# A change to a kernel

A Trainium2 kernel in raw Bass for eight cores. Each change is traced through the code before it is run; then its result is given, and at the end why.

## The inputs

From the reference program:

~~~python
kernel_name = 'mk_flamingo_gated_d2_seqx_r4_b06db5'
~~~

The reference program's inputs, by name, type and shape, before any split over the cores:

~~~text
x: float32 [16, 128, 256]
ctx_1024: float32 [16, 128, 256]
g_xattn: float32 [2]
g_ffn: float32 [2]
L0_xattn_W_Q: float32 [256, 1024]
L0_xattn_W_K: float32 [256, 1024]
L0_xattn_W_V: float32 [256, 1024]
L0_xattn_W_O: float32 [1024, 256]
L0_ffn_gate_w: float32 [32, 256]
L0_ffn_gate_up_w: float32 [32, 256, 256]
L0_ffn_down_w: float32 [32, 256, 128]
L1_xattn_Wq: float32 [256, 256]
L1_xattn_bq: float32 [256]
L1_xattn_Wk: float32 [256, 256]
L1_xattn_bk: float32 [256]
L1_xattn_Wv: float32 [256, 256]
L1_xattn_bv: float32 [256]
L1_ffn_router_w: float32 [4, 256]
L1_ffn_rn_g: float32 [256]
L1_ffn_rn_b: float32 [256]
L1_ffn_w1: float32 [4, 256, 512]
L1_ffn_ln_g: float32 [4, 512]
L1_ffn_ln_b: float32 [4, 512]
L1_ffn_w2: float32 [4, 512, 256]
L1_ffn_on_g: float32 [256]
L1_ffn_on_b: float32 [256]
~~~

## The kernel

This version passes the check below. Parts that the changes do not touch are left out, as marked.

~~~python
import itertools
from contextlib import ExitStack
import concourse.bass as bass
from concourse import mybir
F32 = mybir.dt.float32
F32R = mybir.dt.float32r
ALU = mybir.AluOpType
ACT = mybir.ActivationFunctionType
AX_X = mybir.AxisListType.X
CORES = 8
P = 128
D = 256
KC = D // P
SEQS, SEQ = 16, 128
TILES = SEQS // CORES
TOK = TILES * SEQ
# ... lines 17 to 21 left out
UC = UH // 2
EXPERTS, TOPK, XD = 32, 8, 128
UP = KC * 2 * XD
EW = UP + D
PAIRS = EXPERTS // 2
RAW_SLOTS = 3
SPLIT_SLOTS = 8
WK_PARTS, WQ_PARTS = ((0, 1), (1, 2), (2, 4), (4, 6), (6, 8)), ((0, 2), (2, 4), (4, 6), (6, 8))
WQ_POOL = 2
H_SLOTS = 3
# ... lines 32 to 41 stand in the diff
UNITS_H = [(0, 0), (1, 0), (0, 1), (1, 1)] + [(e, t) for e in range(2, E1) for t in range(TILES)]
UNIT_NO = {unit: i for i, unit in enumerate(UNITS_H)}
NORMS = ([("A", 2)] + [(f"{n}{t}", 1) for n in "BC" for t in range(TILES)] + [("H00", 1), ("H10", 1), ("R", 2)]
         + [(f"H{e}{t}", 1) for e, t in UNITS_H[2:]] + [(f"O{t}", 1) for t in range(TILES)])
NORM_NO = {name: n for n, (name, _) in enumerate(NORMS)}
COLUMNS = [norm for norm in NORMS if norm[0] != "R"] + [("R", 2)]
NORM_AT = {name: sum(k for _, k in COLUMNS[:n]) for n, (name, _) in enumerate(COLUMNS)}
NORM_TILES = sum(k for _, k in NORMS)
NARROW = ("g", "gate", "router", "bq", "bk", "rn_g", "rn_b", "ln_g", "ln_b")
# ... lines 51 to 57 stand in the diff
    with ExitStack() as stack:
        half_lines = itertools.count()
        def sb(name, shape, dt=F32, where=stack):
            return where.enter_context(nc.sbuf_tensor(name, shape, dt))
        def pair(name, shape, where=stack):
            return [sb(f"{name}_hi", shape, F32R, where), sb(f"{name}_lo", shape, F32R, where)]
        def half_line(where=stack):
            where.enter_context(nc.sbuf_tensor(f"half_line{next(half_lines)}", [P, 16], F32))
        def bank(name):
            return stack.enter_context(nc.psum_tensor(name, [P, 512], F32))
        def sems(names):
            return [stack.enter_context(nc.semaphore(n)) for n in names.split()]
        x = sb("x", [P, TILES, D])
        xn = sb("xn", [P, TILES, D])
# ... lines 72 to 74 left out
        xbT = pair("xbT", [P, KC, TOK])
# ... lines 76 to 82 left out
        half_line()
        ckT, cmT = sb("ckT", [P, KC, TOK]), sb("cmT", [P, KC, TOK])
        bq_wide = sb("bq_wide", [P, KC, P])
# ... lines 86 to 94 stand in the diff
        dstats, dmv = sb("dstats", [P, TILES, 6]), sb("dmv", [P, TILES, 2])
        eps_h, cmean = sb("eps_h", [P, TILES]), sb("cmean", [P, TILES])
        ones, warm = sb("ones", [P, P]), sb("warm", [P, 2])
        small = sb("small", [P, sum(SMALL.values())])
        vec, at = {}, 0
        for n, size in SMALL.items():
            vec[n], at = small[:, at:at + size], at + size
        graw = vec["g"]
        gate_raw = vec["gate"].rearrange("p (k e) -> p k e", k=KC)
        router = vec["router"].rearrange("p (k e) -> p k e", k=KC)
        stats, mv = sb("stats", [P, NORM_TILES, 6]), sb("mv", [P, NORM_TILES, 2])
        ve, rstd, shift = (sb(n, [P, NORM_TILES]) for n in ("ve", "rstd", "shift"))
        neghalf = sb("neghalf", [P, TILES])
        neg, sums, rinv = (sb(n, [P, UNITS, UC, 2]) for n in ("neg", "sums", "rinv"))
# ... lines 109 to 115 stand in the diff
        dlog, dex, drest, dtop = (sb(n, [P, TILES, 8]) for n in ("dlog", "dex", "drest", "dtop"))
        dw = sb("dw", [P, TILES, E1])
        with ExitStack() as a:
            w = {n: sb(n, [P, CH, KC, P], F32, a) for n in ("wk", "wq")} | {"wv": sb("wv", [P, KC, HD], F32, a)}
            wo = sb("wo", [P, CH, D], F32, a)
            kT, qT = (sb(n, [P, CH, TOK], F32, a) for n in ("kT", "qT"))
# ... lines 122 to 136 left out
        with ExitStack() as d:
            wd_raw = {n: sb(f"{n}_raw", [P, E1, KC * H1], F32, d) for n in ("w1", "w2")}
            w1 = pair("w1", [P, E1, KC * H1], d)
            z = sb("z", [P, 2, TILES, H1], F32, d)
            a32 = sb("a32", [P, 4, 2, TOK], F32, d)
            oacc, xb, oz, out = (sb(n, [P, TILES, D], F32, d) for n in ("oacc", "xb", "oz", "outs"))
# ... lines 143 to 145 left out
        with ExitStack() as b:
# ... lines 147 to 150 left out
            hx = pair("hx", [P, H_SLOTS, TOK], b)
        with ExitStack() as over_moe:
            sb("under_raw", [P, RAW_SLOTS, 2, EW], F32, over_moe)
            under = SPLIT_SLOTS * EW - KC * HD
            sb("under_hi", [P, under], F32, over_moe)
            wq_hi = sb("wq_hi", [P, CH, KC, P], F32R, over_moe)
            sb("under_lo", [P, under], F32, over_moe)
# ... lines 158 to 164 stand in the diff
            xcT = sb("xcT", [P, KC, TOK], F32, c)
            cp, cpT, bqk = (sb(n, [P, TILES, P], F32, c) for n in ("cp", "cpT", "bqk"))
            stack.push(c.pop_all())
        ring = [bank(f"ring{n}") for n in range(2)]
        sc = [bank(f"sc{n}") for n in range(4)]
        py = [bank(f"py{n}") for n in range(2)]
        x_in, wo_in, ak_in, av_in, aq_in, small_in, rows_in, w1_in, w2_in, out_done = sems(
            "x_in wo_in ak_in av_in aq_in small_in rows_in w1_in w2_in out_done")
        ctx_in, wv_in = sems("ctx_in0 ctx_in1"), sems("wv_in0 wv_in1")
        wk_in, wq_in = (sems(" ".join(f"{n}_in{c}" for c, _ in parts)) for n, parts in (("wk", WK_PARTS), ("wq", WQ_PARTS)))
        moe_in = sems(" ".join(f"moe_in{n}" for n in range(RAW_SLOTS)))
        const_done, tg_done, job_done, warm_done = sems("const_done tg_done job_done warm_done")
        st_done, mv_done, ve_done, rstd_done, shift_done, xn_done = sems("st_done mv_done ve_done rstd_done shift_done xn_done")
        ctx_hi, ctx_lo, xa_turned, xa_hi, wv_high, wv_split, wo_high, wo_split, c_hi, c_lo = sems(
            "ctx_high ctx_split xa_turned xa_hi wv_high wv_split wo_high wo_split c_high c_split")
        o_hi = sems("o_hi0 o_hi1 o_hi2 o_hi3")
        wq_high, wq_split = (sems(" ".join(f"{n}{c}" for c, _ in WQ_PARTS)) for n in ("wq_high", "wq_split"))
        kq_out, xa_out, s_done, neg_done, exp_done, rinv_done, vs_done, pv_done, o_out, o_done, xa_upd = sems(
            "kq_out xa_out s_done neg_done exp_done rinv_done vs_done pv_done o_out o_done xa_upd")
        xb_turned, xb_hi, xb_lo, gate_hi, gate_lo, blog_done, bsilu_done, b_step, share_done = sems(
            "xb_turned xb_hi xb_lo gate_hi gate_lo blog_done bsilu_done b_step share_done")
        whi_done, wlo_done, g_done, u_done, silu_done, h32_done, hhi_done, hlo_done, down_done = sems(
            "whi_done wlo_done g_done u_done silu_done h32_done hhi_done hlo_done down_done")
        y_done = sems("y_done0 y_done1")
        ckm_out, cv_done, cv_out, bq_done, xc_out, cs_done, cneg_done, cexp_done, cinv_done, cm_done, bv_done, cp_out, cu_done, xc_upd = sems(
# ... lines 190 to 205 stand in the diff
        taken |= {f"Z{e}{h}": (a32_done, 4 * e + 2 * h + 2) for e in range(E1) for h in range(2)}
        def bank_of(name):
            return ring[job_no[name] % 2]
        def done_value(name):
            return job_no[name] + 1
        def at_tile(t):
            return slice(t * P, t * P + P)
        def attended_bank(u):
            return sc[0] if u == UNITS - 1 else py[0]
        def second_bank(e, t):
            return sc[0][:, 0:D] if (e, t) == (E1 - 1, 1) else py[e % 2][:, t * D:t * D + D]
        def hidden_bank(i):
            return sc[(i + 2) % 4]
        def h_bank(e):
            return sc[2 + e % 2][:, TOK:2 * TOK]
        def down_bank(e, t):
# ... lines 222 to 228 stand in the diff
            for name, parts, sem in (("wk", WK_PARTS, wk_in), ("wq", WQ_PARTS, wq_in)):
                for n, ((c0, c1), landed) in enumerate(zip(parts, sem)):
                    sp.dma_start(w[name][:, c0:c1, :, :], dram[f"{name}{n}"]).then_inc(landed, 16)
# ... lines 232 to 242 left out
            for p in range(PAIRS):
# ... lines 244 to 248 left out
                if p in W1_AFTER:
                    e = W1_AFTER.index(p)
                    sp.dma_start(wd_raw["w1"][:, e, :], dram["w1"][e, :, :]).then_inc(w1_in, 16)
            for e in range(E1):
                sp.dma_start(wd_raw["w2"][:, e, :], dram["w2"][e, :, :]).then_inc(w2_in, 16)
            for t in range(TILES):
                sp.wait_ge(out_ready, t + 1)
# ... lines 256 to 258 left out
        def _(pool):
            pool.memset(ones[:, :], 1.0).then_inc(const_done, 1)
# ... lines 261 to 267 stand in the diff
                pool.wait_ge(ve_done, NORM_NO[name] + 1)
                n, k = NORM_AT[name], dict(NORMS)[name]
                pool.tensor_tensor(rstd[:, n:n + k], ve[:, n:n + k], neghalf[:, 0:k], ALU.pow).then_inc(rstd_done, 1)
            def weights_lo(e):
                pool.wait_ge(whi_done, e + 1)
                s = e % SPLIT_SLOTS
                if e == SPLIT_SLOTS - 3:
                    pool.wait_ge(job_done, done_value("V3"))
                pool.tensor_tensor(moe[1][:, s, :], moe_raw[:, e // 2 % RAW_SLOTS, e % 2, :], moe[0][:, s, :].bitcast(F32),
                                   ALU.subtract).then_inc(wlo_done, 1)
            def dense_lo(e):
                pool.wait_ge(wd_hi, e + 1)
                pool.tensor_tensor(w1[1][:, e, :], wd_raw["w1"][:, e, :], w1[0][:, e, :].bitcast(F32), ALU.subtract).then_inc(wd_lo, 1)
# ... lines 281 to 285 left out
            for half in range(2):
                pool.wait_ge(wv_high, half + 1)
                for k in range(KC):
                    at = (slice(None), k, slice(half * 512, half * 512 + 512))
                    pool.tensor_tensor(wv[1][at], w["wv"][at], wv[0][at].bitcast(F32), ALU.subtract).then_inc(wv_split, 1)
            for c in range(0, CH, 2):
                pool.wait_ge(wo_high, c // UC + 1)
                at = (slice(None), slice(c, c + 2))
                pool.tensor_tensor(wo_parts[1][at], wo[at], wo_parts[0][at].bitcast(F32), ALU.subtract).then_inc(wo_split, 1)
            for n, name in enumerate(("ak", "av")):
                pool.wait_ge(c_hi, n + 1)
                parts = (ak, av)[n]
                pool.tensor_tensor(parts[1][:, :, :], cw[name][:, :, :], parts[0][:, :, :].bitcast(F32), ALU.subtract).then_inc(c_lo, 1)
            for t in range(TILES):
# ... lines 300 to 302 left out
                pool.wait_ge(xn_done, NORM_AT[f"B{t}"] + 1)
            for e in range(2 * TILES, EXPERTS):
# ... lines 305 to 320 stand in the diff
                act.dma_start(ctxT[:, k, :], dram[f"ctxT{k}"]).then_inc(ctx_in[k], 16)
            def weights_hi(e):
# ... lines 323 to 325 left out
                act.activation(moe[0][:, e % SPLIT_SLOTS, :], moe_raw[:, e // 2 % RAW_SLOTS, e % 2, :], ACT.Copy).then_inc(whi_done, 1)
            def exps(u, halves=range(2)):
                b, c0 = unit(u)
                act.wait_ge(neg_done, u + 1)
                for j in halves:
                    for c in range(UC):
                        ins = act.activation(probs[:, b, 2 * (c0 + c) + j, :], sc[2 * (u % 2) + j][:, at_tile(c)], ACT.Exp,
                                             bias=neg[:, u, c, j:j + 1], accum_out=sums[:, u, c, j:j + 1])
# ... lines 334 to 347 left out
            def attended_hi(u):
                b, c0 = unit(u)
                act.wait_ge(pv_done, u + 1)
                act.activation(oT_parts[0][:, c0:c0 + UC, at_tile(b)], attended_bank(u)[:, :].rearrange("p (c n) -> p c n", c=UC),
                               ACT.Copy).then_inc(o_hi[u], 1)
            def c_weights_hi(parts, name, landed):
                act.wait_ge(landed, 16)
                act.activation(parts[0][:, :, :], cw[name][:, :, :], ACT.Copy).then_inc(c_hi, 1)
# ... lines 356 to 360 left out
            act.activation(xaT[0][:, :, :], sc[0][:, :].rearrange("p (k n) -> p k n", k=KC), ACT.Copy).then_inc(xa_hi, 1)
# ... lines 362 to 365 left out
            queries_out(0)
            queries_out(1)
# ... lines 368 to 374 stand in the diff
            c_weights_hi(ak, "ak", ak_in)
            exps(1)
# ... lines 377 to 388 left out
            act.activation(vec["bv"], vec["bv"], ACT.Copy, scale=tg[:, 1:2]).then_inc(bv_done, 1)
# ... lines 390 to 409 left out
            for e in range(EXPERTS):
# ... lines 411 to 413 left out
                act.activation(silu[:, e % 2, :], sc[e % 2][:, 0:TOK], ACT.Silu).then_inc(silu_done, 1)
                if e == 0:
                    weights_hi(SPLIT_SLOTS - 2)
                    act.wait_ge(blog_done, 1)
                    act.activation(below[:, :, :], blog[:, :, :], ACT.Silu).then_inc(bsilu_done, 1)
                    act.activation(above[:, :, :], blog[:, :, :], ACT.Silu, scale=minus_one[:, 0:1]).then_inc(bsilu_done, 1)
                if e == 1:
                    weights_hi(SPLIT_SLOTS - 1)
                if e >= 2 and e + SPLIT_SLOTS - 2 < EXPERTS:
# ... lines 423 to 426 left out
                act.activation(hx[0][:, e % H_SLOTS, :], h_bank(e), ACT.Copy).then_inc(hhi_done, 1)
                if 0 <= e - DENSE_FROM < E1:
# ... lines 429 to 435 stand in the diff
                    act.activation(w2[0][:, n, :], wd_raw["w2"][:, n, :], ACT.Copy).then_inc(w2_hi, 1)
            act.activation(warm[:, 1:2], neghalf[:, 0:1], ACT.Exp).then_inc(warm_done, 1)
            def x_c(t):
                act.wait_ge(job_done, done_value(f"XC{t}"))
                act.activation(xcT[:, :, at_tile(t)], bank_of(f"XC{t}")[:, 0:D].rearrange("p (k n) -> p k n", k=KC),
                               ACT.Copy).then_inc(xc_out, 1)
# ... lines 442 to 445 left out
            def c_turned(t):
                act.wait_ge(job_done, done_value(f"CP{t}"))
                act.activation(cpT[:, t, :], bank_of(f"CP{t}")[:, 0:P], ACT.Copy).then_inc(cp_out, 1)
            def fold(n):
                act.activation(vec[n], vec[n], ACT.Copy, scale=tg[:, 3:4]).then_inc(fold_done, 1)
# ... lines 451 to 462 left out
            def normalise(i):
                e, t = UNITS_H[i]
                at = NORM_AT[f"H{e}{t}"]
# ... lines 466 to 468 left out
                act.activation(z[:, e % 2, t, :], hidden_bank(i)[:, :], ACT.Identity, scale=rstd[:, at:at + 1],
                               bias=shift[:, at:at + 1]).then_inc(z_done, 1)
            def relu(e):
                for h in range(2):
                    name, n = f"Z{e}{h}", 2 * e + h
                    act.wait_ge(job_done, done_value(name))
                    if n >= 4:
                        act.wait_ge(ax_lo, n - 3)
                    for c in range(2):
                        k = e * HC1 + 2 * h + c
                        act.activation(a32[:, n % 4, c, :], bank_of(name)[:, c * TOK:c * TOK + TOK], ACT.Relu,
                                       scale=vec["ln_g"][:, k:k + 1], bias=vec["ln_b"][:, k:k + 1]).then_inc(a32_done, 1)
            for i in range(2 * TILES):
                normalise(i)
            act.wait_ge(dlog_done, 1)
            act.activation(dex[:, :, 0:E1], dlog[:, :, 0:E1], ACT.Exp).then_inc(dex_done, 1)
# ... lines 485 to 487 left out
            normalise(5)
            relu(2)
# ... lines 490 to 495 stand in the diff
                n, k = NORM_AT[name], dict(NORMS)[name]
                for t in range(k):
                    if ready is not None:
                        dve.wait_ge(*ready(t))
                    dve.bn_stats(stats[:, n + t, :], src(t)).then_inc(st_done, 1)
            def reduced(name, eps=EPS_LN):
                n, k = NORM_AT[name], dict(NORMS)[name]
                for t in range(k):
                    dve.wait_ge(st_done, n + t + 1)
                    dve.bn_aggr(mv[:, n + t, :], stats[:, n + t, :]).then_inc(mv_done, 1)
                dve.wait_ge(mv_done, n + k)
                dve.tensor_scalar(ve[:, n:n + k], mv[:, n:n + k, 1], eps, None, ALU.add).then_inc(ve_done, 1)
            def moments(name, src, ready=None):
                measured(name, src, ready)
                reduced(name)
# ... lines 511 to 530 left out
            dve.tensor_tensor(xaT[1][:, :, :], sc[0][:, :].rearrange("p (k n) -> p k n", k=KC), xaT[0][:, :, :].bitcast(F32),
                              ALU.subtract).then_inc(xa_out, 1)
# ... lines 533 to 537 left out
            for half in range(2):
                dve.wait_ge(wv_in[half], 16)
                at = (slice(None), slice(None), slice(half * 512, half * 512 + 512))
                dve.tensor_copy(wv[0][at], w["wv"][at]).then_inc(wv_high, 1)
            def small_weights():
                dve.wait_ge(small_in, 16)
                for n, by in enumerate(("rn_g", "rn_b")):
                    dve.tensor_tensor(rscaled[:, :, n, :], router, vec[by].unsqueeze(2).broadcast_to([P, KC, E1]), ALU.mult
                                      ).then_inc(rscaled_done, 1)
# ... lines 547 to 555 stand in the diff
                at = (slice(None), slice(half * UC, half * UC + UC))
                dve.tensor_copy(wo_parts[0][at], wo[at]).then_inc(wo_high, 1)
            def minus_max(u):
                dve.wait_ge(s_done, u + 1)
                for j in range(2):
                    ins = dve.tensor_reduce(neg[:, u, :, j], sc[2 * (u % 2) + j][:, :].rearrange("p (c n) -> p c n", c=UC), AX_X,
                                            ALU.max, negate=True)
                ins.then_inc(neg_done, 1)
            def scale_values(u):
                b, c0 = unit(u)
                dve.wait_ge(exp_done, u + 1)
                dve.reciprocal(rinv[:, u, :, :], sums[:, u, :, :]).then_inc(rinv_done, 1)
                dve.wait_ge(rinv_done, u + 1)
                dve.wait_ge(job_done, done_value(f"V{u}"))
                at = slice(c0 * P, (c0 + UC) * P)
# ... lines 571 to 573 left out
            def attended_out(u):
                b, c0 = unit(u)
                at = (slice(None), slice(c0, c0 + UC), at_tile(b))
                values = attended_bank(u)[:, :].rearrange("p (c n) -> p c n", c=UC)
                dve.wait_ge(o_hi[u], 1)
                dve.tensor_tensor(oT_parts[1][at], values, oT_parts[0][at].bitcast(F32), ALU.subtract).then_inc(o_out, 1)
            def add_attention(b):
                dve.wait_ge(o_done, b + 1)
                dve.scalar_tensor_tensor(x[:, b, :], py[1][:, b * D:b * D + D], tg[:, 0:1], x[:, b, :],
                                         ALU.mult, ALU.add).then_inc(xa_upd, 1)
# ... lines 584 to 586 left out
            def x_b_lo(t):
                x_lo("XB", py[0][:, t * D:t * D + D].rearrange("p (k n) -> p k n", k=KC), t, xb_hi, xb_lo, xbT)
            minus_max(0)
            small_weights()
            out_weights_hi(0)
            minus_max(1)
            scale_values(0)
# ... lines 594 to 600 stand in the diff
            dve.wait_ge(aq_in, 16)
            for k in range(KC):
                dve.bn_stats(astats[:, k, :], aq[:, k, :]).then_inc(ast_done, 1)
            for k in range(KC):
                dve.wait_ge(ast_done, k + 1)
                dve.bn_aggr(amv[:, k, :], astats[:, k, :]).then_inc(amv_done, 1)
# ... lines 607 to 609 left out
            for k in range(KC):
                dve.tensor_scalar(aq[:, k, :], aq[:, k, :], amv[:, k, 0:1], None, ALU.subtract).then_inc(aq_centred, 1)
# ... lines 612 to 614 left out
            attended_out(2)
            x_b(0)
            attended_out(3)
# ... lines 618 to 625 stand in the diff
                                     vec["bv"].unsqueeze(1).broadcast_to([P, TILES, D]), ALU.mult, ALU.add).then_inc(cv_out, 1)
            dve.wait_ge(cv_out, 1)
            for t in range(TILES):
                dve.bn_stats(vstats[:, t, :], cv[:, t, 0:D]).then_inc(vst_done, 1)
            x_b_lo(1)
            def values_mean():
                for t in range(TILES):
                    dve.wait_ge(vst_done, t + 1)
                    dve.bn_aggr(vmv[:, t, :], vstats[:, t, :]).then_inc(vmv_done, 1)
            def values_centred(t):
                dve.wait_ge(vmv_done, TILES)
                dve.tensor_scalar(cv[:, t, 0:D], cv[:, t, 0:D], vmv[:, t, 0:1], None, ALU.subtract).then_inc(cv_centred, 1)
# ... lines 638 to 640 left out
            def step(ins, sem=b_step):
                steps[0] += 1
                ins.then_inc(sem, 1)
                dve.wait_ge(sem, steps[0])
            def over(a, n):
# ... lines 646 to 654 stand in the diff
                step(dve.scalar_tensor_tensor(bex, below[:, :, :], -1.0, above[:, :, :], ALU.mult, ALU.mult))
                for t in range(TILES):
                    ins = dve.max(btop[:, t, :], bex[:, t, :])
                step(ins)
                for t in range(TILES):
                    ins = dve.match_replace(brest[:, t, :], btop[:, t, :], bex[:, t, :], -1.0)
                step(ins)
# ... lines 662 to 664 left out
            def shares():
                step(dve.scalar_tensor_tensor(chosen, brest[:, :, :], 0.0, bex, ALU.is_lt, ALU.mult))
                dve.scalar_tensor_tensor(share[:, :, :], chosen, tg[:, 2:3], over(binv, EXPERTS), ALU.mult, ALU.mult).then_inc(share_done, 1)
# ... lines 668 to 701 left out
            def centred_c(t):
                dve.tensor_scalar(xn[:, t, :], x[:, t, :], mv[:, NORM_AT[f"C{t}"], 0:1], None, ALU.subtract).then_inc(xc_centred, 1)
# ... lines 704 to 753 left out
            add_expert(EXPERTS - 1, 0)
            measured_c(0)
            reduced("C0")
            add_expert(EXPERTS - 3, 1)
            add_expert(EXPERTS - 2, 1)
            scores_c(0)
            add_expert(EXPERTS - 1, 1)
# ... lines 761 to 769 stand in the diff
            mean_c(0)
            over_sum_c(1)
# ... lines 772 to 784 left out
            hidden_measured(3)
            hidden_shift(2)
# ... lines 787 to 801 stand in the diff
            step(ins, d_step)
            step(dve.memset(dtop[:, :, 2:8], -5.0), d_step)
            for t in range(TILES):
                ins = dve.match_replace(drest[:, t, :], dtop[:, t, :], dex[:, t, :], -1.0)
            step(ins, d_step)
            step(dve.tensor_reduce(dz[:, :], dex[:, :, 0:E1], AX_X, ALU.add), d_step)
            step(dve.tensor_reduce(dtop2[:, :], dtop[:, :, 0:2], AX_X, ALU.add), d_step)
# ... lines 809 to 812 left out
            def add_second(e, tiles=range(TILES)):
                for t in tiles:
                    dve.wait_ge(second_done, 2 * e + (t + 1 if e == E1 - 1 else 2))
# ... lines 816 to 820 left out
                    else:
                        ins = dve.scalar_tensor_tensor(oacc[:, t, :], y, dw[:, t, e:e + 1], oacc[:, t, :], ALU.mult, ALU.add)
                    ins.then_inc(oacc_done, 1)
            def hidden_split(e):
                for n in (2 * e, 2 * e + 1):
                    s = n % 4
                    dve.wait_ge(a32_done, 2 * n + 2)
                    if n >= 4:
                        dve.wait_ge(second_done, n - 3)
                    dve.tensor_copy(ax[0][:, s, :, :], a32[:, s, :, :]).then_inc(ax_hi, 1)
                    dve.wait_ge(ax_hi, n + 1)
                    dve.tensor_tensor(ax[1][:, s, :, :], a32[:, s, :, :], ax[0][:, s, :, :].bitcast(F32), ALU.subtract).then_inc(ax_lo, 1)
# ... lines 833 to 844 left out
            hidden_reduced(7)
            add_second(0)
# ... lines 847 to 867 stand in the diff
            last_moments(0)
            centred(0)
# ... lines 870 to 874 left out
        def _(pe):
            def turn(name):
                n = job_no[name]
                if n >= 2:
                    pe.wait_ge(*taken[RING_JOBS[n - 2]])
                return bank_of(name)
            def product32(out, stationary, moving, chunks):
                for k in range(chunks):
                    ins = pe.matmul(out, stationary(k), moving(k), start=k == 0, stop=k == chunks - 1)
                return ins
            def product(out, stationary, moving, chunks):
                for k in range(chunks):
# ... lines 887 to 892 stand in the diff
                    pe.matmul(sc[bank][:, 0:P], ones[:, :], ones[:, :], start=True, stop=True)
            def transposed(name, src, t):
                out = turn(name)
                for k in range(KC):
                    ins = pe.transpose(out[:, at_tile(k)], src[:, t, k * P:k * P + P], ident[:, :])
                ins.then_inc(job_done, 1)
            pe.wait_ge(const_done, 1)
# ... lines 900 to 999 left out
            ins.then_inc(job_done, 1)
# ... lines 1001 to 1003 left out
            pe.wait_ge(c_lo, 2)
            pe.wait_ge(exp_done, UNITS)
# ... lines 1006 to 1021 stand in the diff
                if c == 0:
                    pe.wait_ge(aq_centred, KC)
                    pe.wait_ge(ckm_out, KC)
                ins = product32(sc[3][:, c * TOK:c * TOK + TOK], lambda k: aq[:, k, c * P:c * P + P], lambda k: ckT[:, k, :], KC)
# ... lines 1026 to 1031 left out
            def gate_up(e):
                pe.wait_ge(wlo_done, e + 1)
                s = e % SPLIT_SLOTS
                for half, out, sem in ((0, sc[e % 2], g_done), (1, sc[2 + e % 2], u_done)):
# ... lines 1036 to 1043 left out
                    product(out[:, 0:TOK], lambda p, k: moe[p][:, s, (2 * k + half) * XD:(2 * k + half) * XD + XD],
                            lambda q, k: xbT[q][:, k, :], KC).then_inc(sem, 1)
# ... lines 1046 to 1055 left out
            def down(e):
                s = e % SPLIT_SLOTS
                pe.wait_ge(hlo_done, e + 1)
                if e >= 4:
# ... lines 1060 to 1066 stand in the diff
                    if e == EXPERTS - 1 and t:
                        for done in y_done:
                            pe.wait_ge(done, e - 2)
                    product(down_bank(e, t), lambda p, _: hx[p][:, e % H_SLOTS, at_tile(t)],
                            lambda q, _: moe[q][:, s, UP:EW], 1).then_inc(down_done, 1)
            for e in range(EXPERTS):
# ... lines 1073 to 1078 left out
            pe.wait_ge(silu_done, EXPERTS - 1)
            for t in range(TILES):
                product32(sc[0][:, (t + 1) * P:(t + 2) * P], lambda k: bq_wide[:, k, :], lambda k: ckT[:, k, at_tile(t)], KC).then_inc(bq_keys, 1)
# ... lines 1082 to 1085 left out
            def c_scores(t):
                pe.wait_ge(ckm_out, KC + 1)
                pe.wait_ge(xc_out, t + 1)
                product32(sc[t][:, 0:P], lambda k: xcT[:, k, at_tile(t)], lambda k: cmT[:, k, at_tile(t)], KC).then_inc(cs_done, 1)
            def c_turned(t):
                out = turn(f"CP{t}")
                pe.wait_ge(cexp_done, t + 1)
                pe.transpose(out[:, 0:P], cp[:, t, :], ident[:, :]).then_inc(job_done, 1)
            def c_values(t):
                pe.wait_ge(cp_out, t + 1)
                pe.wait_ge(cv_centred, TILES + 1)
                pe.matmul(py[t][:, 0:D + 1], cpT[:, t, :], cv[:, t, 0:D + 1], start=True, stop=True).then_inc(cu_done, 1)
            def x_d(t):
                pe.wait_ge(xc_upd, t + 1)
                transposed(f"XD{t}", xn, t)
            keep_warm(1)
# ... lines 1102 to 1108 stand in the diff
            c_scores(1)
            x_d(0)
            keep_warm(1)
            c_turned(1)
            def hidden_part(i, k):
                e, t = UNITS_H[i]
# ... lines 1115 to 1120 stand in the diff
                    ins = pe.matmul(hidden_bank(i)[:, :], xdT[p][:, k, at_tile(t)], w1[q][:, e, k * H1:k * H1 + H1],
                                    start=k == 0 and n == 0, stop=k == KC - 1 and n == 2)
                if k == KC - 1:
                    ins.then_inc(hid_done, 1)
# ... lines 1125 to 1127 left out
            def turned(e):
                for h in range(2):
                    out = turn(f"Z{e}{h}")
                    for t in range(TILES):
                        pe.wait_ge(z_done, UNIT_NO[e, t] + 1)
                        for c in range(2):
                            at = (2 * h + c) * P
                            ins = pe.transpose(out[:, c * TOK + t * P:c * TOK + t * P + P], z[:, e % 2, t, at:at + P], ident[:, :])
                    ins.then_inc(job_done, 1)
            def second(e):
                if e >= 2:
                    pe.wait_ge(oacc_done, TILES * (e - 1))
                if e == 1:
                    pe.wait_ge(dlogits_done, TILES)
                for c in range(HC1):
                    n = 2 * e + c // 2
                    if c % 2 == 0:
                        pe.wait_ge(ax_lo, n + 1)
                    if c == 0:
                        pe.wait_ge(w2_lo, e + 1)
                    for t in range(TILES):
                        for k, (p, q) in enumerate(PASSES):
                            ins = pe.matmul(second_bank(e, t), ax[p][:, n % 4, c % 2, at_tile(t)], w2[q][:, e, c * D:c * D + D],
                                            start=c == 0 and t == 0 and k == 0, stop=c == HC1 - 1 and k == len(PASSES) - 1,
                                            skip_group_check=True)
                    if c % 2:
                        ins.then_inc(second_done, 1)
# ... lines 1155 to 1166 stand in the diff
            hidden_part(0, 1)
            x_d(1)
            for i in range(1, 2 * TILES):
                hidden(i)
# ... lines 1171 to 1177 stand in the diff
            hidden(5)
            turned(1)
# ... lines 1180 to 1225 left out
    for core in range(CORES):
# ... lines 1227 to 1236 left out
~~~

## The check

Each version is built for the chip and then run in the instruction-level simulator with its race detector on. The run must end, and the outputs must be finite and agree with the reference within bounds. A version can fail by a data race, a semaphore race, a deadlock, NaN or inf, wrong values, a read of memory that it has not written, or a refusal by the build. The simulator fills memory that was never written with NaN and refuses most reads of bytes that still belong to an earlier tile.

## Change 1, to the kernel above

~~~diff
--- before.py
+++ after.py
@@ -32,10 +32,10 @@
 XA_AT = CH - 4
 DENSE_FROM = 22
 SECOND_FROM = 27
+THIRD_AFTER = ("H00", "H01", "H11")
 W1_AFTER = (6, 8, 10, 12)
 E1, H1 = 4, 512
 HC1 = H1 // P
-E2S = E1 - 1
 EPS_LN = 1e-5
 EPS_GATE = 1e-8
 PASSES = ((0, 0), (0, 1), (1, 0))
@@ -51,7 +51,7 @@
 SMALL = {"g": 4, "gate": KC * EXPERTS, "router": KC * E1, "bq": KC, "bk": KC, "rn_g": KC, "rn_b": KC,
          "ln_g": E1 * HC1, "ln_b": E1 * HC1, "bv": D, "on_g": D, "on_b": D}
 RING_JOBS = ([f"K{i}" for i in range(CH // 2)] + [f"Q{i}" for i in range(CH // 2)] + [f"V{n}" for n in range(4)]
-             + ["CK", "RS", "LG"]
+             + ["CK", "LG"]
              + ["XC0", "CP0", "XC1", "XD0", "CP1", "XD1"]
              + [f"Z{e}{h}" for e in range(E1) for h in range(2)])
 def program(nc, dram):
@@ -86,9 +86,11 @@
         cv = sb("cv", [P, TILES, D + 16])
         ident = sb("ident", [P, P])
         tg = sb("tg", [P, 4])
-        gate = pair("gate", [P, KC, EXPERTS])
+        gate = sb("gate", [P, KC, 2, EXPERTS], F32R)
         rscaled, rsums = sb("rscaled", [P, KC, 2, E1]), sb("rsums", [P, E1])
-        rg = pair("rg", [P, KC, E1])
+        rg = sb("rg", [P, KC, 2, E1], F32R)
+        blogits, rlogits = sb("blogits", [P, TILES, EXPERTS]), sb("rlogits", [P, TILES, E1])
+        sb("spare_line", [P, 24])
         dlogits = sb("dlogits", [P, TILES, E1])
         astats, amv = sb("astats", [P, KC, 6]), sb("amv", [P, KC, 2])
         vstats, vmv = sb("vstats", [P, TILES, 6]), sb("vmv", [P, TILES, 2])
@@ -109,7 +111,7 @@
         bneg, btotal, binv = (sb(n, [P, TILES]) for n in ("bneg", "btotal", "binv"))
         blog, brest, share = (sb(n, [P, TILES, EXPERTS]) for n in ("blog", "brest", "share"))
         below, above = (sb(n, [P, TILES, EXPERTS]) for n in ("below", "above"))
-        minus_one = sb("minus_one", [P, 1])
+        minus_one, eps_ln, root = sb("minus_one", [P, 1]), sb("eps_ln", [P, 1]), sb("root", [P, TILES])
         btop = sb("btop", [P, TILES, TOPK])
         cneg, csums, cinv = (sb(n, [P, TILES]) for n in ("cneg", "csums", "cinv"))
         dneg, dz, dtop2, dden, dinv = (sb(n, [P, TILES]) for n in ("dneg", "dz", "dtop2", "dden", "dinv"))
@@ -158,7 +160,7 @@
             wv_hi = sb("wv_hi", [P, KC, HD], F32R, over_moe)
         wq, wv = [wq_hi, wq_lo], [wv_hi, wv_lo]
         with ExitStack() as c:
-            w2 = pair("w2", [P, E2S, HC1 * D], c)
+            w2 = pair("w2", [P, E1, HC1 * D], c)
             half_line(c)
             xdT = pair("xdT", [P, KC, TOK], c)
             ax = pair("ax", [P, 4, 2, TOK], c)
@@ -190,16 +192,16 @@
             "ckm_out cv_done cv_out bq_done xc_out cs_done cneg_done cexp_done cinv_done cm_done bv_done cp_out cu_done xc_upd")
         ast_done, amv_done, aq_centred, vst_done, vmv_done, cv_centred, xc_centred, cscaled_done, cmean_done, bq_keys, bqk_out, dst_done, dmv_done, eps_done = sems(
             "ast_done amv_done aq_centred vst_done vmv_done cv_centred xc_centred cscaled_done cmean_done bq_keys bqk_out dst_done dmv_done eps_done")
-        wd_hi, wd_lo, xd_hi, xd_lo, rscaled_done, rg_hi, rg_lo, rsum_done, logits_done, dlogits_done, dlog_done, dex_done, d_step = sems(
-            "wd_hi wd_lo xd_hi xd_lo rscaled_done rg_hi rg_lo rsum_done logits_done dlogits_done dlog_done dex_done d_step")
-        w2_hi, w2_lo, ax_hi, ax_lo, hid_done, z_done, a32_done, second_done, oacc_done, fold_done, oz_done, xb_done, out_ready = sems(
-            "w2_high w2_split ax_high ax_split hid_done z_done a32_done second_done oacc_done fold_done oz_done xb_done out_ready")
+        wd_hi, wd_lo, xd_hi, xd_lo, rscaled_done, rg_hi, rg_lo, rsums_done, rsum_done, logits_done, rlogits_done, dlogits_done, dlog_done, dex_done, d_step = sems(
+            "wd_hi wd_lo xd_hi xd_lo rscaled_done rg_hi rg_lo rsums_done rsum_done logits_done rlogits_done dlogits_done dlog_done dex_done d_step")
+        w2_hi, w2_lo, ax_hi, ax_lo, hid_done, z_done, a32_done, second_done, oacc_done, fold_done, oz_done, xb_done, root_done, rroot_done, out_ready = sems(
+            "w2_high w2_split ax_high ax_split hid_done z_done a32_done second_done oacc_done fold_done oz_done xb_done root_done rroot_done out_ready")
         job_no = {name: n for n, name in enumerate(RING_JOBS)}
         routed = ring[job_no["LG"] % 2]
-        bex, chosen = (routed[:, n * TILES * EXPERTS:(n + 1) * TILES * EXPERTS].rearrange("p (t e) -> p t e", e=EXPERTS) for n in (1, 2))
+        bex, chosen = (routed[:, n * TILES * EXPERTS:(n + 1) * TILES * EXPERTS].rearrange("p (t e) -> p t e", e=EXPERTS) for n in (2, 3))
         taken = {f"K{i}": (kq_out, i + 1) for i in range(CH // 2)} | {f"Q{i}": (kq_out, CH // 2 + i + 1) for i in range(CH // 2)}
         taken |= {f"V{n}": (vs_done, n + 1) for n in range(4)}
-        taken |= {"CK": (ckm_out, KC), "RS": (rsum_done, 1), "LG": (blog_done, 1)}
+        taken |= {"CK": (ckm_out, KC), "LG": (blog_done, 1)}
         for t in range(TILES):
             taken |= {f"XC{t}": (xc_out, t + 1), f"CP{t}": (cp_out, t + 1),
                       f"XD{t}": (xd_lo, t + 1)}
@@ -222,7 +224,7 @@
             return (*py, *ring)[(e + t * (e == EXPERTS - 1)) % 4][:, t * D:t * D + D]
         def unit(u):
             return u * UH // HEADS, u * UC % CH
-        CONSTS = 5
+        CONSTS = 6
         block = stack.enter_context(nc.Block())
         @block.sync
         def _(sp):
@@ -261,7 +263,8 @@
             pool.memset(ident[:, :], 0.0).then_inc(const_done, 1)
             pool.memset(neghalf[:, :], -0.5).then_inc(const_done, 1)
             pool.memset(minus_one[:, :], -1.0).then_inc(const_done, 1)
-            pool.wait_ge(const_done, 4)
+            pool.memset(eps_ln[:, :], EPS_LN).then_inc(const_done, 1)
+            pool.wait_ge(const_done, 5)
             pool.affine_select(out=ident[:, :], in_=ident[:, :], compare_op=ALU.not_equal, fill=1.0, base=0,
                                pattern=[[-1, P]], channel_multiplier=1).then_inc(const_done, 1)
             def rsqrt(name):
@@ -305,16 +308,22 @@
                 weights_lo(e)
             for e in range(E1):
                 dense_lo(e)
-            def second_lo(e):
+            def second_lo(e, quarter=None):
                 pool.wait_ge(w2_hi, e + 1)
-                pool.tensor_tensor(w2[1][:, e, :], wd_raw["w2"][:, e, :], w2[0][:, e, :].bitcast(F32), ALU.subtract).then_inc(w2_lo, 1)
+                n = HC1 * D // 4
+                at = slice(None) if quarter is None else slice(quarter * n, quarter * n + n)
+                pool.tensor_tensor(w2[1][:, e, at], wd_raw["w2"][:, e, at], w2[0][:, e, at].bitcast(F32), ALU.subtract).then_inc(w2_lo, 1)
             pool.wait_ge(down_done, TILES * (EXPERTS - SPLIT_SLOTS + 3))
             second_lo(0)
-            for name, _ in NORMS[NORM_NO["C0"]:]:
+            for name, _ in NORMS[NORM_NO["C0"]:NORM_NO["O0"]]:
                 rsqrt(name)
                 if name == "C1":
+                    pool.wait_ge(xc_centred, TILES)
                     second_lo(1)
                     second_lo(2)
+                    second_lo(3, 0)
+                if name in THIRD_AFTER:
+                    second_lo(3, THIRD_AFTER.index(name) + 1)
         @block.scalar
         def _(act):
             for k in range(KC):
@@ -368,7 +377,7 @@
             act.wait_ge(small_in, 16)
             act.activation(tg[:, :], graw, ACT.Tanh).then_inc(tg_done, 1)
             act.wait_ge(tg_done, 1)
-            act.activation(gate[0][:, :, :], gate_raw, ACT.Copy).then_inc(gate_hi, 1)
+            act.activation(gate[:, :, 0, :], gate_raw, ACT.Copy).then_inc(gate_hi, 1)
             queries_out(2)
             queries_out(3)
             exps(0)
@@ -429,7 +438,7 @@
                     n = e - DENSE_FROM
                     act.wait_ge(w1_in, 16 * E1)
                     act.activation(w1[0][:, n, :], wd_raw["w1"][:, n, :], ACT.Copy).then_inc(wd_hi, 1)
-                if 0 <= e - SECOND_FROM < E2S:
+                if 0 <= e - SECOND_FROM < E1:
                     n = e - SECOND_FROM
                     act.wait_ge(w2_in, 16 * E1)
                     act.wait_ge(wlo_done, EXPERTS)
@@ -490,6 +499,13 @@
             normalise(6)
             normalise(7)
             relu(3)
+            def last_root(t):
+                n = NORM_AT[f"O{t}"]
+                act.wait_ge(mv_done, n + 1)
+                act.activation(root[:, t:t + 1], mv[:, n, 1:2], ACT.Sqrt, bias=eps_ln[:, 0:1]).then_inc(root_done, 1)
+            act.activation(warm[:, 1:2], ones[:, 0:1], ACT.Sqrt).then_inc(warm_done, 1)
+            for t in range(TILES):
+                last_root(t)
         @block.vector
         def _(dve):
             def measured(name, src, ready=None):
@@ -547,9 +563,9 @@
                 dve.tensor_scalar(bq_wide[:, :, :], vec["bq"].unsqueeze(2).broadcast_to([P, KC, P]), D ** -0.5, None, ALU.mult
                                   ).then_inc(bq_done, 1)
                 dve.wait_ge(rscaled_done, 2)
-                dve.tensor_copy(rg[0][:, :, :], rscaled[:, :, 0, :]).then_inc(rg_hi, 1)
+                dve.tensor_copy(rg[:, :, 0, :], rscaled[:, :, 0, :]).then_inc(rg_hi, 1)
                 dve.wait_ge(rg_hi, 1)
-                dve.tensor_tensor(rg[1][:, :, :], rscaled[:, :, 0, :], rg[0][:, :, :].bitcast(F32), ALU.subtract).then_inc(rg_lo, 1)
+                dve.tensor_tensor(rg[:, :, 1, :], rscaled[:, :, 0, :], rg[:, :, 0, :].bitcast(F32), ALU.subtract).then_inc(rg_lo, 1)
             def out_weights_hi(half):
                 dve.wait_ge(wo_in, 16)
                 dve.wait_ge(job_done, done_value(f"K{CH // 2 - 1}"))
@@ -594,7 +610,7 @@
             out_weights_hi(1)
             minus_max(2)
             dve.wait_ge(gate_hi, 1)
-            dve.tensor_tensor(gate[1][:, :, :], gate_raw, gate[0][:, :, :].bitcast(F32), ALU.subtract).then_inc(gate_lo, 1)
+            dve.tensor_tensor(gate[:, :, 1, :], gate_raw, gate[:, :, 0, :].bitcast(F32), ALU.subtract).then_inc(gate_lo, 1)
             scale_values(1)
             attended_out(0)
             minus_max(3)
@@ -618,8 +634,6 @@
             x_b_lo(0)
             add_attention(1)
             x_b(1)
-            dve.wait_ge(job_done, done_value("RS"))
-            dve.tensor_copy(rsums[:, :], bank_of("RS")[:, 0:E1]).then_inc(rsum_done, 1)
             dve.wait_ge(cv_done, 1)
             dve.wait_ge(bv_done, 1)
             dve.scalar_tensor_tensor(cv[:, :, 0:D], sc[1][:, :].rearrange("p (t n) -> p t n", t=TILES), tg[:, 1:2],
@@ -646,9 +660,10 @@
                 return a[:, :].unsqueeze(2).broadcast_to([P, TILES, n])
             def routing():
                 dve.wait_ge(job_done, done_value("LG"))
-                logits = bank_of("LG")[:, 0:TILES * EXPERTS].rearrange("p (t e) -> p t e", e=EXPERTS)
-                step(dve.tensor_reduce(bneg[:, :], logits, AX_X, ALU.max, negate=True))
-                dve.scalar_tensor_tensor(blog[:, :, :], logits, -1.0, over(bneg, EXPERTS), ALU.add, ALU.add).then_inc(blog_done, 1)
+                halves_of = bank_of("LG")[:, 0:2 * TILES * EXPERTS].rearrange("p (t h e) -> p t e h", h=2, e=EXPERTS)
+                step(dve.tensor_reduce(blogits[:, :, :], halves_of, AX_X, ALU.add))
+                step(dve.tensor_reduce(bneg[:, :], blogits[:, :, :], AX_X, ALU.max, negate=True))
+                dve.scalar_tensor_tensor(blog[:, :, :], blogits[:, :, :], -1.0, over(bneg, EXPERTS), ALU.add, ALU.add).then_inc(blog_done, 1)
             def largest():
                 dve.wait_ge(bsilu_done, 2)
                 step(dve.reciprocal(above[:, :, :], above[:, :, :]))
@@ -761,9 +776,11 @@
             measured_c(1)
             reduced("C1")
             centred_c(0)
+            centred_c(1)
             over_sum_c(0)
+            dve.wait_ge(rsums_done, 1)
+            dve.tensor_copy(rsums[:, :], sc[3][:, TOK:TOK + E1]).then_inc(rsum_done, 1)
             add_c(0)
-            centred_c(1)
             scores_c(1)
             x_d_lo(0)
             moments_d(0)
@@ -787,15 +804,22 @@
             hidden_reduced(3)
             dve.wait_ge(rstd_done, NORM_NO["R"] + 1)
             dve.wait_ge(logits_done, 1)
+            dve.tensor_reduce(rlogits[:, :, :], py[1][:, 0:2 * TILES * E1].rearrange("p (t h e) -> p t e h", h=2, e=E1), AX_X, ALU.add
+                              ).then_inc(rlogits_done, 1)
+            dve.wait_ge(rlogits_done, 1)
             dve.wait_ge(rsum_done, 1)
             for t in range(TILES):
-                dve.scalar_tensor_tensor(dlogits[:, t, :], py[1][:, t * E1:t * E1 + E1], rstd[:, r + t:r + t + 1],
+                dve.scalar_tensor_tensor(dlogits[:, t, :], rlogits[:, t, :], rstd[:, r + t:r + t + 1],
                                          rsums[:, :], ALU.mult, ALU.add).then_inc(dlogits_done, 1)
             hidden_shift(3)
             dve.wait_ge(dlogits_done, TILES)
             steps[0] = 1
             step(dve.tensor_reduce(dneg[:, :], dlogits[:, :, :], AX_X, ALU.max, negate=True), d_step)
             dve.tensor_tensor(dlog[:, :, 0:E1], dlogits[:, :, :], over(dneg, E1), ALU.add).then_inc(dlog_done, 1)
+            dve.wait_ge(fold_done, 2)
+            dve.wait_ge(cmean_done, TILES)
+            for t in range(TILES):
+                dve.scalar_tensor_tensor(xb[:, t, :], xn[:, t, :], cmean[:, t:t + 1], vec["on_b"], ALU.add, ALU.add).then_inc(xb_done, 1)
             dve.wait_ge(dex_done, 1)
             for t in range(TILES):
                 ins = dve.max(dtop[:, t, :], dex[:, t, :])
@@ -847,21 +871,24 @@
             hidden_shift(7)
             hidden_split(2)
             add_second(1)
-            dve.wait_ge(fold_done, 2)
-            dve.wait_ge(cmean_done, TILES)
-            for t in range(TILES):
-                dve.scalar_tensor_tensor(xb[:, t, :], xn[:, t, :], cmean[:, t:t + 1], vec["on_b"], ALU.add, ALU.add).then_inc(xb_done, 1)
+            hidden_split(3)
             add_second(2)
             def last_moments(t):
                 add_second(E1 - 1, (t,))
-                moments(f"O{t}", lambda _: oacc[:, t, :], lambda _: (oacc_done, TILES * (E1 - 1) + t + 1))
+                measured(f"O{t}", lambda _: oacc[:, t, :], lambda _: (oacc_done, TILES * (E1 - 1) + t + 1))
+                n = NORM_AT[f"O{t}"]
+                dve.wait_ge(st_done, n + 1)
+                dve.bn_aggr(mv[:, n, :], stats[:, n, :]).then_inc(mv_done, 1)
+                dve.wait_ge(mv_done, n + 1)
             def centred(t):
                 n = NORM_AT[f"O{t}"]
                 dve.scalar_tensor_tensor(oz[:, t, :], oacc[:, t, :], mv[:, n, 0:1], vec["on_g"],
                                          ALU.subtract, ALU.mult).then_inc(oz_done, 1)
             def finished(t):
                 n = NORM_AT[f"O{t}"]
-                dve.wait_ge(rstd_done, NORM_NO[f"O{t}"] + 1)
+                dve.wait_ge(root_done, t + 1)
+                dve.reciprocal(rstd[:, n:n + 1], root[:, t:t + 1]).then_inc(rroot_done, 1)
+                dve.wait_ge(rroot_done, t + 1)
                 dve.wait_ge(oz_done, t + 1)
                 dve.wait_ge(xb_done, t + 1)
                 dve.scalar_tensor_tensor(out[:, t, :], oz[:, t, :], rstd[:, n:n + 1], xb[:, t, :], ALU.mult, ALU.add).then_inc(out_ready, 1)
@@ -887,6 +914,11 @@
                     for n, (p, q) in enumerate(PASSES):
                         ins = pe.matmul(out, stationary(p, k), moving(q, k), start=k == 0 and n == 0,
                                         stop=k == chunks - 1 and n == 2)
+                return ins
+            def both_halves(out, stationary, moving, n):
+                for k in range(KC):
+                    pe.matmul(out, stationary(0, k), moving[:, k, :, :], start=k == 0, stop=False, skip_group_check=True)
+                    ins = pe.matmul(out[:, 0:n], stationary(1, k), moving[:, k, 0, :], start=False, stop=k == KC - 1, skip_group_check=True)
                 return ins
             def keep_warm(n, bank=3):
                 for _ in range(n):
@@ -1006,16 +1038,12 @@
             for t in range(TILES):
                 ins = product(sc[1][:, t * D:t * D + D], lambda p, k: ctx[p][:, k, at_tile(t)], lambda q, k: av[q][:, k, :], KC)
             ins.then_inc(cv_done, 1)
-            out = turn("RS")
-            pe.wait_ge(rscaled_done, 2)
-            product32(out[:, 0:E1], lambda k: ones[:, :], lambda k: rscaled[:, k, 1, :], KC).then_inc(job_done, 1)
             def router_logits(t):
                 if t == 0:
                     turn("LG")
                     pe.wait_ge(gate_lo, 1)
                 pe.wait_ge(xb_lo, t + 1)
-                ins = product(bank_of("LG")[:, t * EXPERTS:t * EXPERTS + EXPERTS], lambda p, k: xbT[p][:, k, at_tile(t)],
-                              lambda q, k: gate[q][:, k, :], KC)
+                ins = both_halves(bank_of("LG")[:, 2 * t * EXPERTS:2 * (t + 1) * EXPERTS], lambda p, k: xbT[p][:, k, at_tile(t)], gate, EXPERTS)
                 if t == TILES - 1:
                     ins.then_inc(job_done, 1)
             def query_keys(c):
@@ -1060,7 +1088,7 @@
                     for done in y_done:
                         pe.wait_ge(done, e - 3)
                 elif e >= 2:
-                    pe.wait_ge(*taken["RS"])
+                    pe.wait_ge(*taken["CK"])
                     pe.wait_ge(*taken["LG"])
                     pe.wait_ge(share_done, 1)
                 for t in range(TILES):
@@ -1102,7 +1130,9 @@
             x_c(0)
             keep_warm(2)
             c_scores(0)
-            keep_warm(3)
+            pe.wait_ge(rscaled_done, 2)
+            product32(sc[3][:, TOK:TOK + E1], lambda k: ones[:, :], lambda k: rscaled[:, k, 1, :], KC).then_inc(rsums_done, 1)
+            keep_warm(4)
             c_turned(0)
             x_c(1)
             c_values(0)
@@ -1115,6 +1145,8 @@
                 if k == 0:
                     pe.wait_ge(xd_lo, t + 1)
                     pe.wait_ge(wd_lo, e + 1)
+                    if i == 1:
+                        pe.wait_ge(rsum_done, 1)
                     if i >= 4:
                         pe.wait_ge(z_done, i - 3)
                 for n, (p, q) in enumerate(PASSES):
@@ -1155,12 +1187,14 @@
             def second_last():
                 e = E1 - 1
                 pe.wait_ge(oacc_done, TILES * (e - 1))
+                pe.wait_ge(w2_lo, E1 + 3)
                 for t in range(TILES):
                     for c in range(HC1):
                         n = 2 * e + c // 2
-                        pe.wait_ge(a32_done, 2 * n + c % 2 + 1)
-                        ins = pe.matmul(second_bank(e, t), a32[:, n % 4, c % 2, at_tile(t)], wd_raw["w2"][:, e, c * D:c * D + D],
-                                        start=c == 0, stop=c == HC1 - 1)
+                        pe.wait_ge(ax_lo, n + 1)
+                        for k, (p, q) in enumerate(PASSES):
+                            ins = pe.matmul(second_bank(e, t), ax[p][:, n % 4, c % 2, at_tile(t)], w2[q][:, e, c * D:c * D + D],
+                                            start=c == 0 and k == 0, stop=c == HC1 - 1 and k == len(PASSES) - 1)
                     ins.then_inc(second_done, 1)
             hidden_part(0, 0)
             c_values(1)
@@ -1171,7 +1205,7 @@
             pe.wait_ge(rg_lo, 1)
             pe.wait_ge(cmean_done, TILES)
             for t in range(TILES):
-                ins = product(py[1][:, t * E1:t * E1 + E1], lambda p, k: xdT[p][:, k, at_tile(t)], lambda q, k: rg[q][:, k, :], KC)
+                ins = both_halves(py[1][:, 2 * t * E1:2 * (t + 1) * E1], lambda p, k: xdT[p][:, k, at_tile(t)], rg, E1)
             ins.then_inc(logits_done, 1)
             turned(0)
             hidden(4)
~~~

### Trace

1. Hunks in order.
   - `E2S` goes; `THIRD_AFTER` arrives.
   - `RS` leaves `RING_JOBS`.
   - `gate` and `rg` become single tiles with a half axis; `blogits`, `rlogits`, `spare_line`, `eps_ln` and `root` are new.
   - `w2` holds four experts.
   - New semaphores are `rsums_done`, `rlogits_done`, `root_done`, `rroot_done`; `bex` and `chosen` move to n = 2, 3; `taken` loses RS; CONSTS becomes 6.
   - Pool: `eps_ln` memset, quartered `second_lo`, and a wait on `xc_centred`.
   - Scalar: `gate` half 0, a fourth `w2` copy, `last_root`.
   - Vector: split `rg` and `gate`, summed logits, `rsums` read from `sc[3]`, `centred_c(1)` and `xb` earlier, `hidden_split(3)`, reciprocal of `root`.
   - Tensor: `both_halves`, row sums in `sc[3]`, `keep_warm(4)`, a `rsum_done` wait, a three-pass `second_last`.

2. Is there space, and are the overlays safe? EW = 768. From a common base the MoE area holds raw at 0..18432, hi slots at 18432 + 3072s, and lo slots at 43008 + 3072s, ending at 67584. In `c`, `w2` hi is 0..16384, `w2` lo 16384..32768, `xdT` 32832..36928, `ax` to 53312, `xcT` to 55360, and `bqk` ends at 58432. That stays under 67584, so the larger `w2` does not raise the peak.

3. Does `w2` overwrite live weights? Hi lies in raw, guarded by `act.wait_ge(wlo_done, EXPERTS)`. Lo 0 (16384..20480) touches slot 0; the wait is `down_done` >= 2*27 = 54, so expert 26 is done and expert 24 has left slot 0. Lo 3 (28672..32768) touches slots 3 and 4. It follows the C1 `rsqrt`, whose `ve_done` comes after `add_expert(EXPERTS - 1, 1)`, so every down product is finished.

4. Counts for the fourth expert. The scalar copies run at e = 27, 28, 29, 30, giving `w2_hi` 4. `w2_lo` rises 1, 2, 3, then by four quarters (after C1, H00, H01, H11) to 7, and `pe.wait_ge(w2_lo, E1 + 3)` asks for 7. `second(2)` asks for 3 and gets whole experts 0 to 2, since pool increments in its program order.

5. `hidden_split(3)`: n = 6 and 7 wait for `a32_done` 14 and 16, and `second_done` 3 and 4. Those come from `relu(3)` and `second(1)`. `relu(3)` at n = 6 needs `ax_lo` 3, long passed. `second_last` needs `oacc_done` 4, from `add_second(1)`, which precedes `hidden_split(3)` on the vector queue. No cycle appears.

6. `both_halves`: at k = 0 the wide matmul sets bits on 64 columns; the narrow one adds onto the first 32; k = 1 adds to both. Tile 1's start clears the bank's bits, but the Trainium skill's PSUM page says only bits are cleared, not data, and tile 0's sum is finished. `halves_of` is columns 0..127, `bex` 128..191, `chosen` 192..255: disjoint. For `rlogits` the widths are 16 columns of `py[1]`, and `second(1)` still waits on `dlogits_done`.

7. Final norm: `mv_done` n + 1 gates `Sqrt`, `root_done` t + 1 gates the reciprocal, and `rroot_done` t + 1 gates its use. Pool stops at `NORM_NO["O0"]`, so no one waits on the vanished `ve_done`. The constants count 5 memsets plus the select: 6. Writers of `eps_ln` and `ones` are pool memsets long before.

8. The earlier `xb` waits for `fold_done` 2 before `dex_done`. The calls to `fold` are in left-out scalar lines, so their place relative to `normalise(4)` cannot be seen. Nothing printed makes a cycle.

9. Ring parity. CH = 8, so K, Q and V are jobs 0..11, CK is 12. Before: RS 13, LG 14, XC0 15 (`ring[1]`). After: LG 13 (`ring[1]`), XC0 14 (`ring[0]`), CP0 15, XC1 16, XD0 17, CP1 18, XD1 19. Every job from LG on changes bank. LG follows V3's `vs_done` 4; experts 2 and 3 wait for CK, LG and `share_done`, which covers both rings.

10. Who else holds `ring[0]` at XC0? `down_bank(30, t)` gives index 30 % 4 = 2, so `ring[0]`, tile 1 at columns 256..511. `down_bank(31, 0)` is `ring[1]` and `down_bank(31, 1)` is `py[0]`. So old XC0 shared a bank with `add_expert(31, 0)`; new XC0 shares one with `add_expert(30, 1)`.

11. Is `add_expert(30, 1)` ordered before XC0? The vector queue runs `add_expert(EXPERTS - 1, 0)`, `measured_c(0)`, `reduced("C0")`, `add_expert(EXPERTS - 3, 1)`, `add_expert(EXPERTS - 2, 1)`, `scores_c(0)`. The tile 1 additions sit where XC0 and `c_scores(0)` run. `turn("XC0")` waits only for CK's `ckm_out`, far earlier. The last down product waits for `y_done` 29, which covers expert 28 only. XC0 itself cannot wait for `centred_c(0)`, since that follows `scores_c(0)`. The wait inside the tensor engine's `x_c` is in left-out lines; the printed lines hold nothing that covers expert 30, tile 1.

12. If `x_c(0)` waits only for tile 0's residual, the transpose writes `ring[0]` columns 0..255, and the scalar copy reads them, while vector reads columns 256..511 of that bank. The PSUM page says two engines on one bank and quadrant collide even at disjoint columns. The kernel guards against exactly this elsewhere: `down_bank` moves (31, 1) away and `second_bank` moves (3, 1) to `sc[0]`.

13. Row sums: `product32(sc[3][:, TOK:TOK + E1], ...)` is followed at once by `keep_warm(4)`, which writes `sc[3][:, 0:P]`. The vector copy waits for `rsums_done`, posted before those matmuls. It follows `over_sum_c(0)`, whose body is left out; if that waits only on the exponentials, no printed wait puts the copy after `keep_warm(4)`. That is the same bank again, though in time the warm matmuls probably end first. The later `keep_warm(1)` follows `x_d(0)`, whose `xc_upd` comes after the copy, and `hidden_part(1, 0)` waits for `rsum_done`.

14. Weighing: counts, overlays, arithmetic and the second-layer change close. What remains open is bank ordering. The first met is XC0 in `ring[0]` against `add_expert(30, 1)`, caused by dropping RS; next is `keep_warm(4)` against the `rsums` copy. Both hinge partly on left-out waits, so the forecast is a PSUM bank conflict with moderate confidence.

Verdict before the run: it fails with a data race (chance of passing: 42 in 100).

### Result

The version failed with a data race.

~~~text
PsumBankConflict: PSUM bank conflict (core 0): DVE READ(ring0) and the earlier PE WRITE(ring0) both use PSUM bank 0, partitions 0-31, and nothing orders them: the earlier instruction is PE instruction #836 and engine DVE is only synchronized with PE instructions through #830.
Prior Instruction I-2624 :  PE Matmult out=[dt.float32@ring0_set+128:[[512, 128], [1, 128]]] in=[dt.float32@ident_set:[[128, 128], [1, 128]], dt.float32@x_set+128:[[512, 128], [1, 128]]] start_tensor_calc=True stop_tensor_calc=True is_transpose=True tile_size=(128, 128) tile_position=(0, 0)  update:S[job_done]++1
Current Instruction I-1278 : DVE TensorScalarPtr wait:S[y_done1]>=30 out=[dt.float32@x_set+256:[[512, 128], [1, 256]]] in=[dt.float32@ring0_set+256:[[512, 128], [1, 256]], dt.float32@share_set+62:[[64, 128], [1, 1]], dt.float32@x_set+256:[[512, 128], [1, 256]]] op0=AluOpType.mult reverse0=False op1=AluOpType.add reverse1=False apply_transpose=False is_tensor_scalar_addr=False is_scalar_tensor_tensor=True is_tensor_tensor_scan=False negate_second_output=False  update:S[y_done1]++1
~~~

## Trying a fix

Steps 10 to 12 found it. PE #836 is XC0's second transpose, `ring0_set+128` from `x_set+128`; DVE reads `ring0_set+256` with `share_set+62`, expert 30, tile 1. Reversing the rings in `down_bank` restores XC0's pairing with (31, 0). Step 13's `sc[3]` exposure needs the row sums issued after `keep_warm(4)`.

~~~diff
--- before.py
+++ after.py
@@ -222,5 +222,5 @@
             return sc[2 + e % 2][:, TOK:2 * TOK]
         def down_bank(e, t):
-            return (*py, *ring)[(e + t * (e == EXPERTS - 1)) % 4][:, t * D:t * D + D]
+            return (*py, *ring[::-1])[(e + t * (e == EXPERTS - 1)) % 4][:, t * D:t * D + D]
         def unit(u):
             return u * UH // HEADS, u * UC % CH
@@ -1131,7 +1131,7 @@
             keep_warm(2)
             c_scores(0)
+            keep_warm(4)
             pe.wait_ge(rscaled_done, 2)
             product32(sc[3][:, TOK:TOK + E1], lambda k: ones[:, :], lambda k: rscaled[:, k, 1, :], KC).then_inc(rsums_done, 1)
-            keep_warm(4)
             c_turned(0)
             x_c(1)
~~~

XC0 now shares `ring[0]` with expert 31, tile 0, whose sum it needs; CP0 shares `ring[1]` with expert 30, and its scores follow `add_expert(30, 1)`. Experts 2 and 3 still wait for CK, LG and `share_done`. The row sums now finish after the warm matmuls. No count or space total changes. The remaining risk is a left-out line that names a ring directly, or a second fault in the moved `xb` lines, which seems smaller than even. Chance of passing: 77 in 100.

The patched version passed the check.

The pass bears out the cause, and the check finds no further fault in the patched version, though it was not run on a chip. The patch cures the bank conflict by pairing, adds no wait and gives up no part of the change. The message shows that XC0 reads tile 0 of `x`, which expert 31's addition writes; the wait that orders the two, and the link from the scores to CP0, stand in left-out lines. The `sc[3]` hunk was not tested alone, so that fault is not proven. Shifting the parity in `bank_of` and `routed` is another place to mend.

## Why change 1 failed

The deciding rule is the message's, and the Trainium skill's PSUM page agrees: two engines in one bank and quadrant collide even at disjoint columns. Before the change XC0 was in `ring[1]`, beside expert 31's tile 0, whose addition it likely awaits anyway. After it XC0 was in `ring[0]`, beside expert 30's tile 1, and nothing ordered the transposes against that addition: the `turn` wait on CK covers only an earlier ring job. On a chip, overlap in time raises `PSUM_COLLISION` and can corrupt the vector read.

The trace in hindsight. The forecast was right. Steps 9 to 11 decided it, and they hold. Steps 8, 11, 12 and 13 rested on left-out bodies; the message settles 11. The second doubt, `keep_warm(4)` in `sc[3]` against the `rsums` copy, was never run on its own: the patched version issues the row sums after the warm matmuls, so its pass does not tell whether the old order would have failed. The patched version keeps the earlier `fold_done` wait, so step 8's doubt brought no deadlock in the simulator.

To carry over. When a job is dropped from, added to or moved in a list whose index parity picks the PSUM bank, recompute the bank of every job whose index changes. For each, look for an order against the other engines' accesses to any column of that bank in the same quadrants.
